# A change to a kernel

A Trainium2 kernel in raw Bass. Each change is traced through the code before it is run; then its result is given, and at the end why.

## The inputs

The reference program's inputs, by name, type and shape:

~~~text
L0_attn_x: float32 [1, 4096, 256]
L0_attn_ln_w: float32 [256]
L0_attn_ln_b: float32 [256]
L0_attn_W_in: float32 [256, 768]
L0_attn_conv_w: float32 [384, 3]
L0_attn_A: float32 [16, 16]
L0_attn_Bm: float32 [16, 384]
L0_attn_Cm: float32 [384, 16]
L0_attn_W_out: float32 [384, 256]
L0_ffn_sim_matrix: float32 [256, 16]
L0_ffn_gates: float32 [16]
L0_ffn_q_proj: float32 [16, 256, 128]
L0_ffn_k_proj: float32 [16, 256, 128]
L0_ffn_v_proj: float32 [16, 256, 128]
L0_ffn_o_proj: float32 [16, 128, 256]
L0_c: float32 [1, 256]
L0_wmod: float32 [256, 1536]
~~~

## The kernel

This version passes the check below. Parts that the changes do not touch are left out, as marked.

~~~python
from contextlib import ExitStack
import concourse.bass as bass
from concourse import mybir
F32 = mybir.dt.float32
F32R = mybir.dt.float32r
ALU = mybir.AluOpType
ACT = mybir.ActivationFunctionType
AX_X = mybir.AxisListType.X
def adaln_block_kernel(nc, x, ln_w, ln_b, w_in, conv_w, a_mat, a_mat_t, bm_t, cm_t, w_out,
                       sim, gates, q_proj, k_proj, v_proj, o_proj, cond, wmod, out):
    P = 128
    N, C = x.shape
    KC = C // P
    INNER = w_in.shape[1] // 2
    FI = INNER // P
    S = a_mat.shape[0]
    TAPS = conv_w.shape[1]
    E, _, H = q_proj.shape
    BT = 512
    TT = BT // P
    NB = N // BT
# ... lines 22 to 28 left out
    SCAN = BT.bit_length() - 1
    X2_COLS = TT * C
# ... lines 31 to 39 left out
    def wait(eng, sem, value):
        if not isinstance(value, int) or value > 0:
            eng.wait_ge(sem, value)
    class Link:
        def __init__(self, eng, sem, per):
            self.eng, self.sem, self.per, self.n, self.base = eng, sem, per, 0, 0
        def block(self, i, p):
            assert self.n in (0, self.per), (self.sem, self.n)
            self.n, self.base = 0, upto(i, p, self.per)
        def done(self, ins):
            ins.then_inc(self.sem, 1)
            self.n += 1
        def wait(self):
            self.eng.wait_ge(self.sem, self.base + self.n)
# ... lines 54 to 64 left out
    with ExitStack() as whole:
# ... lines 66 to 69 left out
        def sem(name):
            return whole.enter_context(nc.semaphore(name))
        sb = alloc(whole)
        ident = sb("ident", [P, P])
        ones_f = sb("ones_f", [P, P])
        ones_r = sb("ones_r", [1, P], F32R)
        modv = sb("modv", [P, 6, C])
# ... lines 77 to 79 left out
        ps = whole.enter_context(nc.psum_tensor("ps", [P, 8, 512], F32))
        memory = sb("memory", [P, 11 * C * TT + 768])
        taken = [0]
        def carve(shape, at=None):
            n = 1
            for d in shape:
                n *= d
            start = taken[0] if at is None else at
            taken[0] = max(taken[0], start + n)
            assert taken[0] <= memory.shape[1]
            flat = memory[:, start:start + n]
            if len(shape) == 1:
                return flat
            if len(shape) == 2:
                return flat.rearrange("p (a b) -> p a b", b=shape[1])
            return flat.rearrange("p (a b c) -> p a b c", b=shape[1], c=shape[2])
# ... lines 96 to 101 left out
        sg = carve([FI, BT])
        n2 = carve([TT, C], at=2 * X2_COLS)
        ht = carve([KC, BT], at=3 * X2_COLS)
        h2 = carve([TT, C])
        x2 = carve([TT, C])
        gy = carve([FI, BT])
        h2t = carve([KC, BT])
        wmod_at = taken[0]
        data = carve([FI, BT + TAPS - 1])
        cv = carve([FI, BT])
        wmod_ld = carve([KC, 6 * C], at=wmod_at)
        win = carve([KC, 2 * INNER], at=5 * X2_COLS)
# ... lines 114 to 120 stand in the diff
        win_hi = memory_r[:, 0:WIN_COLS].rearrange("p (k n) -> p k n", k=KC)
        win_lo = memory_r[:, WIN_COLS:2 * WIN_COLS].rearrange("p (k n) -> p k n", k=KC)
        xt_parts = memory_r[:, 2 * WIN_COLS:].rearrange("p (q l k n) -> p q l k n", q=2, l=2, k=KC)
        xt_hi = [xt_parts[:, q, 0] for q in range(2)]
        xt_lo = [xt_parts[:, q, 1] for q in range(2)]
# ... lines 126 to 131 left out
        w_hi = sb("w_hi", [P, KC, E, 3, H], F32R)
        w_lo = sb("w_lo", [P, KC, E, 3, H], F32R)
        wst = sb("wst", [P, 2, KC, 3, H])
        pad = 4 * S
        powers = sb("powers", [P, SCAN, pad + P])
# ... lines 137 to 140 left out
        sim_sq = sb("sim_sq", [P, KC, E])
        sig_gates = sb("sig_gates", [P, E])
        col_inv = sb("col_inv", [P, E])
        half_e = sb("half_e", [P, E])
        wout = sb("wout", [P, FI, C])
        cm_parts = sb("cm_parts", [3 * S, INNER], F32R)
        rank = sb("rank", [P, TT, E])
        c_col = sb("c_col", [P, KC])
        c_sig = sb("c_sig", [P, KC])
# ... lines 150 to 159 left out
        scan_s = [sb("scan_a", [P, GT]), sb("scan_b", [P, GT])]
        carry = sb("carry", [P, 1])
# ... lines 162 to 167 stand in the diff
        w_cur = sb("w_cur", [P, 2, TT, E])
        lg = sb("lg", [P, TT, E])
# ... lines 170 to 179 left out
        g_tmp = w_all[:].rearrange("p n e -> p (n e)").rearrange("p (g c) -> p g c", g=2)
        carriers = sem("carriers")
        params_in = sem("params_in")
# ... lines 183 to 189 stand in the diff
        sig_ready = sem("sig_ready")
        win_hi_ready = sem("win_hi_ready")
        cm_hi_ready = sem("cm_hi_ready")
        pre_dve = sem("pre_dve")
        sn_ready = sem("sn_ready")
# ... lines 195 to 200 stand in the diff
        col_ss = sem("col_ss")
        pow_mm = sem("pow_mm")
        pow_ready = sem("pow_ready")
# ... lines 204 to 209 left out
        ht_ready = sem("ht_ready")
        ht_lo_ready = sem("ht_lo_ready")
# ... lines 212 to 216 left out
        csig_ready = sem("csig_ready")
        u_ready = sem("u_ready")
        r_ready = sem("r_ready")
        bu_mm = sem("bu_mm")
        bu_ready = sem("bu_ready")
# ... lines 222 to 263 left out
        win_free = sem("win_free")
        STEPS = TT * E
# ... lines 266 to 280 stand in the diff
        def apart(eng):
            eng.sem_inc(carriers, 1)
        def pw_m(k, shift=0):
            return powers[:, k, pad - S * shift:pad - S * shift + P]
        with nc.Block() as block:
# ... lines 286 to 296 stand in the diff
                    (simt, sim.rearrange("(k p) e -> p k e", p=P)),
                    (sig_gates[:], gates.rearrange("(a e) -> a e", a=1).to_broadcast([P, E])),
# ... lines 299 to 302 left out
                assert len(params) == N_PARAMS
                for dst, src in params:
                    sp.dma_start(dst, src).then_inc(params_in, 16)
                sp.wait_ge(zeroed, 1)
                for g in range(NB):
# ... lines 308 to 319 stand in the diff
                    sp.dma_start(scan_s[0][:], bu_dram[bass.ds(i * 2 + p, 1)].rearrange("a p t -> p (a t)")
                                 ).then_inc(scan_in, 16)
                def states_round(i, p):
# ... lines 323 to 328 left out
                    for n, l in enumerate((0, 1, 0)):
                        sp.dma_start(st_parts[n * S:(n + 1) * S, :].bitcast(F32).rearrange("s (g t) -> s g t", g=NB),
                                     st_dram[l, bass.ds(i * 2 + p, 1)].rearrange("a (g s) t -> s (a g) t", s=S)
                                     ).then_inc(st_in, 16)
                def x2_store(i, p):
                    sp.wait_ge(x2_ready, upto(i, p, 1, 1))
                    sp.dma_start(tok_view(x2_dram)[:, tiles(i, p, 0, TT), :], x2).then_inc(x2_out, 16)
# ... lines 336 to 356 stand in the diff
                    if ahead >= 1:
                        states_round(*following(i, p))
                        x2_store(*following(i, p))
                    if ahead >= 2:
                        scan_load(i + 1, p)
                    if ahead == 0:
                        for g in range(NB):
                            if g == 0:
# ... lines 365 to 369 left out
                                sp.wait_ge(u_ready, NB)
# ... lines 371 to 386 left out
            def _(pool):
                nc.gpsimd.memset(powers_t, 0.0)
                nc.gpsimd.memset(powers[:], 0.0).then_inc(zeroed, 1)
# ... lines 390 to 392 left out
                nc.gpsimd.memset(ones_f[:], 1.0).then_inc(pool_const, 1)
                pool.wait_ge(pool_const, 1)
                nc.gpsimd.affine_select(out=ident[:], in_=ones_f[:], compare_op=ALU.is_equal, fill=0.0, base=0,
                                        pattern=[[1, P]], channel_multiplier=-1).then_inc(pool_const, 1)
                for e in range(E):
                    ins = nc.gpsimd.memset(rank[:, :, e], float(E - e))
                ins.then_inc(pool_const, 1)
                pool.wait_ge(col_ss, 1)
                nc.gpsimd.tensor_tensor(col_inv[:], col_inv[:], half_e[:], ALU.pow).then_inc(col_inv_ready, 1)
# ... lines 402 to 411 left out
                def low_hidden(i, p):
                    pool.wait_ge(ht_ready, upto(i, p, 1, 1))
                    nc.gpsimd.tensor_tensor(xt_lo[1 - p], ht, xt_hi[1 - p].bitcast(F32), ALU.subtract
                                            ).then_inc(ht_lo_ready, 1)
# ... lines 416 to 421 left out
                def residual(i, p):
                    pool.wait_ge(n2_ready, upto(i, p, 1, 1))
                    ga = modv[:, 2:3, :].to_broadcast([P, TT, C])
                    nc.gpsimd.tensor_tensor(hb, hb, ga, ALU.mult).then_inc(h_scaled, 1)
# ... lines 426 to 428 left out
                    nc.gpsimd.tensor_tensor(x2, xt, hb, ALU.add).then_inc(r_ready, 1)
                def conv_out(i, p):
                    pool.wait_ge(csig_ready, upto(i, p, 1, 1))
                    nc.gpsimd.tensor_tensor(sg, sg, cv, ALU.mult).then_inc(u_ready, 1)
                def row_norms(i, p):
# ... lines 434 to 436 left out
                    link_b.done(nc.gpsimd.tensor_scalar(sumsq[:], sumsq[:], 1e-24, None, ALU.max))
                    link_b.wait()
                    nc.gpsimd.tensor_tensor(inv_norm[:], sumsq[:], minus_half[:], ALU.pow
                                            ).then_inc(inv_norm_ready, 1)
                    pool.wait_ge(h2t_ready, upto(i, p, 1, 1))
# ... lines 442 to 451 stand in the diff
                        low_hidden(*a)
                    second_norm(*c)
                    row_norms(*c)
                    if ahead >= 2:
                        conv_out(*a)
                        residual(*a)
                pieces(2, (0, 0), (0, 1))
                def slot(i, p, ahead):
                    if ahead:
                        pieces(ahead, following(i, p), (i + 1, p))
# ... lines 462 to 478 stand in the diff
                    for k in range(KC):
                        nc.scalar.activation(ht[:, k], ps[:, X1 + k, :], ACT.Identity,
                                             bias=lnb[:, k:k + 1], scale=lnw[:, k:k + 1])
                        ins = nc.scalar.activation(xt_hi[1 - p][:, k], ps[:, X1 + k, :], ACT.Identity,
                                                   bias=lnb[:, k:k + 1], scale=lnw[:, k:k + 1])
                    ins.then_inc(ht_ready, 1)
                def project_out(i, p, first=False):
                    wait(act, conv_ready, upto(i, p, 1, 0))
                    wait(act, u_ready, upto(i, p, 1, 0))
                    if first:
                        act.wait_ge(mod_mm, 1)
                        nc.scalar.mul(data[:, :, 0:TAPS - 1], ident[:, 0:FI * (TAPS - 1)].rearrange(
                            "p (f j) -> p f j", f=FI), 0.0)
                    else:
                        nc.scalar.copy(data[:, :, 0:TAPS - 1], data[:, :, BT:BT + TAPS - 1]).then_inc(halo_ready, 1)
                        act.wait_ge(halo_ready, upto(i, p, 1, 0))
                    for f in range(2 * FI):
                        act.wait_ge(proj_mm, upto(i, p, 2 * FI, f + 1))
                        src = ps[:, X0 + (f + 2) % 3, :]
                        if f < FI:
                            nc.scalar.copy(data[:, f, TAPS - 1:], src)
                            nc.scalar.mul(cv[:, f], src, cw[:, f, TAPS - 1:TAPS]).then_inc(proj_evac, 1)
                        else:
                            if f == FI:
                                wait(act, out_mm, upto(i, p, 1, 0))
                            nc.scalar.activation(gy[:, f - FI], src, ACT.Sigmoid).then_inc(proj_evac, 1)
                def conv_sigmoid(i, p):
                    act.wait_ge(conv_ready, upto(i, p, 1, 1))
                    wait(act, bu_mm, upto(i, p, 1, 0))
                    act.wait_ge(ht_lo_ready, upto(i, p, 1, 1))
                    nc.scalar.activation(sg, cv, ACT.Sigmoid).then_inc(csig_ready, 1)
                def bu_store(i, p):
                    act.wait_ge(bu_mm, upto(i, p, 1, 1))
                    wait(act, bu_out, upto(i, p, 16, 0))
                    nc.scalar.copy(bu[:], ps[0:S, X1, :]).then_inc(bu_ready, 1)
                    act.wait_ge(bu_ready, upto(i, p, 1, 1))
# ... lines 515 to 524 left out
                def x_parts(i, p):
# ... lines 526 to 530 left out
                    if not (isinstance(i, int) and 2 * i + p == NB - 1):
                        act.wait_ge(proj_mm, upto(i, p, 2 * FI, 4 * FI))
                    nc.scalar.copy(xt_hi[p], src).then_inc(h2t_ready, 1)
                def exp(i, p):
                    act.wait_ge(shifted_ready, upto(i, p, 1, 1))
                    nc.scalar.activation(shifted[:], shifted[:], ACT.Exp).then_inc(exp_ready, 1)
                def evacuate(i, p, t):
                    act.wait_ge(qk_mm, upto(i, p, TT, t + 1))
                    wait(act, qk_out[t % 2], upto(i, p, 16 * TT // 2, 16 * (t // 2)))
                    nc.scalar.copy(qk_st[:, t % 2], ps[:, QK_BANK, 0:2 * P].rearrange("p (a n) -> p a n", a=2)
                                   ).then_inc(qk_ready, 1)
                    act.wait_ge(qk_ready, upto(i, p, TT, t + 1))
# ... lines 543 to 555 stand in the diff
                    tile(0)
                    if ahead >= 2:
                        project_out(*a)
                    tile(1)
                    row_squares(*c)
# ... lines 561 to 571 stand in the diff
                    else:
                        act.wait_ge(q_in, 16)
                        act.wait_ge(moe_mm, (NB - 1) * STEPS)
                        nc.scalar.copy(q_hi[:, 0], q_st[:, 0]).then_inc(q_hi_ready, 1)
                        for t in range(TT):
                            for g in (2 * t, 2 * t + 1):
                                if g < NB - 1:
                                    act.wait_ge(kv_in[g], 32)
                                    nc.scalar.copy(k_hi[:, g * BT:(g + 1) * BT], k_t[:, g * BT:(g + 1) * BT]
# ... lines 581 to 583 left out
                            act.wait_ge(qk_out[n], 16 * NB * TT // 2)
                            act.wait_ge(v_out[n], 16 * NB * TT // 2)
# ... lines 586 to 642 stand in the diff
                        ins = nc.vector.bn_stats(bst[:, n, t], src[:, t])
                    chain.done(ins)
# ... lines 645 to 663 left out
                def norm_piece(n, i, p):
                    if n == 0:
                        link.block(i, p)
                        dve.wait_ge(x_in, upto(i, p, 16, 16))
                        stats(xt, 0, link).then_inc(mv_ready, 1)
                    elif n == 1:
                        wait(dve, r_ready, upto(i, p, 1, 0))
                        dve.wait_ge(mv_ready, upto(i, p, 2, 1))
                        link.done(modulate(hb, xt, 0, 1))
                    elif n == 2:
                        link.wait()
                        dve.wait_ge(rs_ready, upto(i, p, 2, 1))
                        link.done(shift(hb, 0, 0))
                    elif n == 3:
                        link.wait()
                        stats(hb, 1, link).then_inc(mv_ready, 1)
                    else:
                        wait(dve, bu_mm, upto(i, p, 1, 0))
                        dve.wait_ge(rs_ready, upto(i, p, 2, 2))
                        normalize(n2, hb, 1).then_inc(n2_ready, 1)
                def conv_piece(j, i, p):
                    if j == 0:
                        taps.block(i, p)
                        dve.wait_ge(proj_evac, upto(i, p, 2 * FI, FI))
                    else:
                        taps.wait()
                    for f in range(FI):
                        ins = nc.vector.scalar_tensor_tensor(out=cv[:, f], in0=data[:, f, j:j + BT],
                                                             scalar=cw[:, f, j:j + 1], in1=cv[:, f],
                                                             op0=ALU.mult, op1=ALU.add)
                    if j < TAPS - 2:
                        taps.done(ins)
                    else:
                        ins.then_inc(conv_ready, 1)
# ... lines 698 to 702 left out
                def scan_step(k, i, p):
                    if k == 0 and isinstance(i, int) and i == 0 and p == 0:
                        dve.wait_ge(scan_in, 16)
                    dve.wait_ge(scan_mm, upto(i, p, SCAN, k + 1))
                    tt(scan_s[(k + 1) % 2][:], scan_s[k % 2][:], ps[:, X0, (k % 2) * GT:(k % 2 + 1) * GT], ALU.add
                       ).then_inc(scan_add, 1)
                def state_parts(i, p):
                    dve.wait_ge(scan_add, upto(i, p, SCAN, SCAN))
                    wait(dve, st_out, upto(i, p, 32, 0))
                    nc.vector.tensor_copy(s_parts[:, 0], scan_s[SCAN % 2][:]).then_inc(s_hi_ready, 1)
# ... lines 713 to 715 left out
                def gate_times_y(i, p):
                    dve.wait_ge(y_mm, upto(i, p, 1, 1))
                    dve.wait_ge(proj_evac, upto(i, p, 2 * FI, 2 * FI))
                    tt(gy, gy, ps[:, X0:X0 + FI, :], ALU.mult).then_inc(gy_ready, 1)
# ... lines 720 to 722 left out
                def x2_piece(n, i, p):
                    if n == 0:
# ... lines 725 to 727 left out
                        tt(x2, x2, out_ps, ALU.add).then_inc(x2_ready, 1)
# ... lines 729 to 750 left out
                def route_piece(n, i, p):
# ... lines 752 to 766 left out
                    elif n == 2:
                        link.wait()
                        tt(shifted[:], gated[:], wide(g_max[:]), ALU.subtract).then_inc(shifted_ready, 1)
# ... lines 770 to 815 left out
                NORM_PIECES, X2_PIECES, ROUTE_PIECES = 5, 5, 11
                def piece(n, kind, c, a, ahead):
# ... lines 818 to 825 left out
                    elif kind == "x2":
                        x2_piece(n, *c)
                    elif kind == "route":
                        route_piece(n, *c)
                def max_piece(n):
# ... lines 831 to 868 stand in the diff
                    for s in range(STEPS):
                        t, e = divmod(s, E)
                        dve.wait_ge(moe_mm, upto(i, p, STEPS, s + 1))
                        src, w, dst = ps[:, s % MOE_BANKS, 0:H3], w_cur[:, p, t, e:e + 1], acc[:, t % 2]
                        if e == 0:
                            wait(dve, qk_mm, upto(i, p, TT, t - 1))
                            wait(dve, v_out[t % 2], upto(i, p, 16 * TT // 2, 16 * (t // 2)))
                            ts(dst, src, w, None, ALU.mult).then_inc(moe_acc, 1)
                        else:
                            dve.wait_ge(moe_acc, upto(i, p, STEPS, s))
                            nc.vector.scalar_tensor_tensor(out=dst, in0=src, scalar=w, in1=dst,
                                                           op0=ALU.mult, op1=ALU.add).then_inc(moe_acc, 1)
                        if ahead:
# ... lines 882 to 888 left out
                            if s >= DVE_ROUTE and s - DVE_ROUTE < ROUTE_PIECES:
                                route_piece(s - DVE_ROUTE, *c)
                        elif s >= MAX_FROM and (s - MAX_FROM) % 2 == 1 and (s - MAX_FROM) // 2 < MAX_EARLY:
                            max_piece((s - MAX_FROM) // 2)
# ... lines 893 to 909 stand in the diff
                        for t in range(TT):
                            ins = nc.tensor.transpose(ps[:, X1 + k, t * P:(t + 1) * P],
                                                      n2[:, t, k * P:(k + 1) * P], ident[:])
                    ins.then_inc(n2_transposed, 1)
                def project(f, i, p):
                    if f == 0:
                        pe.wait_ge(ht_lo_ready, upto(i, p, 1, 1))
                        wait(pe, x2_ready, upto(i, p, 1, 0))
                    wait(pe, proj_evac, upto(i, p, 2 * FI, f - 2))
# ... lines 919 to 924 left out
                def input_term(i, p):
                    pe.wait_ge(u_ready, upto(i, p, 1, 1))
                    pe.wait_ge(proj_evac, upto(i, p, 2 * FI, 2 * FI))
# ... lines 928 to 932 left out
                def carry_piece(i, p):
                    pe.wait_ge(w_ready, upto(i, p, 1, 0))
                    pe.wait_ge(s_parts_ready, upto(i, p, 1, 0))
                    nc.tensor.matmul(ps[0:S, X0, P:P + 1], powers[:, 0, pad + P - S:pad + P],
                                     scan_s[SCAN % 2][:, GT - 1:GT], start=True, stop=True).then_inc(carry_mm, 1)
                def scan_piece(k, i, p, first=False):
                    d = 1 << k
                    if k:
                        pe.wait_ge(scan_add, upto(i, p, SCAN, k))
# ... lines 942 to 952 left out
                def y_piece(i, p, ahead):
                    pe.wait_ge(st_in, upto(i, p, 48, 48))
                    pe.wait_ge(bu_ready, upto(i, p, 1, 1))
                    if ahead >= 2:
                        pe.wait_ge(ht_ready, upto(i, p, 1, 2))
# ... lines 958 to 969 left out
                def h2_transposes(i, p):
                    pe.wait_ge(h2_ready, upto(i, p, 1, 1))
                    if not (isinstance(i, int) and 2 * i + p == NB - 1):
                        pe.wait_ge(proj_evac, upto(i, p, 2 * FI, 4 * FI))
# ... lines 974 to 985 left out
                def qk_transposes(i, p, t):
# ... lines 987 to 989 left out
                    nc.tensor.transpose(ps[:, QK_BANK, P:2 * P], acc[:, t % 2, H:2 * H], ident[:]).then_inc(qk_mm, 1)
                def max_piece(n):
# ... lines 992 to 995 left out
                    if n >= 2:
# ... lines 997 to 1019 stand in the diff
                out_piece(0, 0)
                for f in range(2 * FI):
# ... lines 1022 to 1026 left out
                pe.wait_ge(w_lo_ready, E)
                def slot(i, p, ahead):
                    c, a = following(i, p), (i + 1, p)
                    pe.wait_ge(xlo_ready, upto(i, p, 1, 1))
                    for s in range(STEPS):
                        t, e = divmod(s, E)
                        wait(pe, moe_acc, upto(i, p, STEPS, s - MOE_BANKS + 1))
                        rows = slice(t * P, (t + 1) * P)
                        for k in range(KC):
                            for n, (x_part, w_part) in enumerate(((xt_hi, w_hi), (xt_hi, w_lo), (xt_lo, w_hi))):
                                ins = nc.tensor.matmul(
                                    ps[:, s % MOE_BANKS, 0:H3], x_part[p][:, k, rows],
# ... lines 1039 to 1045 stand in the diff
                                carry_piece(*c)
                            if s in SCAN_AT:
                                scan_piece(SCAN_AT[s], *c)
                            if s == PE_Y:
                                y_piece(*c, ahead)
# ... lines 1051 to 1133 left out
        with nc.Block() as block:
# ... lines 1135 to 1153 left out
            def _(pool):
                def finish_tile(i, p, t):
                    pool.wait_ge(y_acc, upto(i, p, TT * E, (t + 1) * E))
                    wait(pool, out_done[t % 2], upto(i, p, 16 * TT // 2, 16 * (t // 2)))
                    nc.gpsimd.tensor_tensor(yo[:, t % 2], y[:, t % 2], modv[:, 5], ALU.mult).then_inc(yo_scaled, 1)
# ... lines 1159 to 1161 left out
                    nc.gpsimd.tensor_tensor(yo[:, t % 2], yo[:, t % 2], x2b[:, t], ALU.add).then_inc(yo_ready, 1)
# ... lines 1163 to 1182 left out
            def _(act):
# ... lines 1184 to 1186 left out
                def split_q(i, p):
                    act.wait_ge(q_in, upto(i, p, 16, 16))
                    nc.scalar.copy(q_hi[:, p], q_st[:, p]).then_inc(q_hi_ready, 1)
                def split_v(g):
                    act.wait_ge(kv_in[g], 32)
                    nc.scalar.copy(v_hi[:, g * TT:(g + 1) * TT], v_all[:, g * TT:(g + 1) * TT]).then_inc(v_hi_ready, 1)
                def max_row(i, p):
                    act.wait_ge(neg_mm, upto(i, p, 1, 1))
                    nc.scalar.copy(neg_row[:, p], ps[0:1, NEG_BANK, :]).then_inc(neg_row_ready, 1)
                def start():
                    last_keys = slice(N - BT, N)
                    act.wait_ge(kv_in[NB - 1], 32)
                    nc.scalar.copy(k_hi[:, last_keys], k_t[:, last_keys]).then_inc(k_hi_ready, 1)
# ... lines 1200 to 1203 left out
                def body(i, p, first, last):
                    more = not last and not (isinstance(i, int) and i == NB // 2 - 1)
                    for j in range(NT):
# ... lines 1207 to 1212 left out
                        if first and O_FROM <= j < O_FROM + E // 2:
                            pair = slice(2 * (j - O_FROM), 2 * (j - O_FROM) + 2)
                            nc.scalar.copy(o_hi[:, pair], o_stage[:, pair]).then_inc(o_hi_ready, 1)
# ... lines 1216 to 1228 left out
                    nc.scalar.copy(ot_hi[:, p], ps[:, O_BANK + p, :]).then_inc(ot_hi_ready, 1)
# ... lines 1230 to 1233 left out
            def _(dve):
# ... lines 1235 to 1272 left out
                def low_part(i, p, j):
                    dve.wait_ge(p_hi_ready, upto(i, p, NT, j + 1))
                    wait(dve, pv_mm, upto(i, p, NT, j - PB + 1))
                    nc.vector.tensor_tensor(p_lo[:, j % PB], pf[:, j % PB], p_hi[:, j % PB].bitcast(F32),
                                            ALU.subtract).then_inc(p_lo_ready, 1)
                def accumulate(i, p, j):
                    t, pair = divmod(j, PAIRS)
                    dve.wait_ge(o_mm, upto(i, p, NT, j + 1))
                    for n in range(2):
                        e = 2 * pair + n
                        src, w = ps[:, Y_BANK + j % 2, n * C:(n + 1) * C], w_out_s[:, p, t, e:e + 1]
                        if e == 0:
                            wait(dve, yo_ready, upto(i, p, TT, t - 1))
                            nc.vector.tensor_scalar(y[:, t % 2], src, w, None, ALU.mult).then_inc(y_acc, 1)
# ... lines 1287 to 1423 left out
~~~

## The check

Each version is built for the chip and then run in the instruction-level simulator with its race detector on. The run must end, and the outputs must be finite and agree with the reference within bounds. A version can fail by a data race, a semaphore race, a deadlock, NaN or inf, wrong values, a read of memory that it has not written, or a refusal by the build. The simulator fills memory that was never written with NaN and refuses most reads of bytes that still belong to an earlier tile.

## Change 1, to the kernel above

~~~diff
--- before.py
+++ after.py
@@ -114,7 +114,8 @@
         cm_ld = carve([INNER], at=4 * X2_COLS)[0:3 * S]
         c_bc = carve([KC, P], at=4 * X2_COLS + INNER)
         simt = carve([KC, E], at=4 * X2_COLS + INNER + KC * P)
-        powers_t = carve([2, P], at=6 * X2_COLS + FI * BT)
+        powers_t = carve([2, P], at=4 * X2_COLS + INNER + KC * P + KC * E)
+        w_third = carve([KC, 3, H], at=6 * X2_COLS + FI * BT)
         assert 2 * N <= taken[0]
         memory_r = sb("memory_r", [P, 4 * INNER * KC + 4 * KC * BT], F32R)
         WIN_COLS, XT_COLS = KC * 2 * INNER, KC * BT
@@ -162,6 +163,7 @@
         s_parts = sb("s_parts", [P, 2, GT], F32R)
         st_parts = sb("st_parts", [3 * S, BT], F32R)
         bu = sb("bu", [S, BT])
+        w_staged = [wst[:, 0], wst[:, 1], w_third]
         w_stage = wst[:].rearrange("p a k t h -> p (a k t h)")
         acc = w_stage[:, 0:2 * H3].rearrange("p (a n) -> p a n", a=2)
         qk_st = w_stage[:, 2 * H3:2 * H3 + 4 * P].rearrange("p (a b n) -> p a b n", a=2, b=2)
@@ -183,7 +185,9 @@
         zeroed = sem("zeroed")
         a_in = sem("a_in")
         x_in = sem("x_in")
-        w_in_sem = [sem("w_in0"), sem("w_in1")]
+        cond_in = sem("cond_in")
+        wmod_in = sem("wmod_in")
+        w_in_sem = [sem(f"w_in{n}") for n in range(3)]
         w_hi_ready = sem("w_hi_ready")
         w_lo_ready = sem("w_lo_ready")
         pool_const = sem("pool_const")
@@ -195,6 +199,7 @@
         wout_ready = sem("wout_ready")
         col_inv_ready = sem("col_inv_ready")
         mod_mm = sem("mod_mm")
+        mod_copied = sem("mod_copied")
         mod_ready = sem("mod_ready")
         parts_ready = sem("parts_ready")
         colnorm_mm = sem("colnorm_mm")
@@ -266,15 +271,16 @@
         MOE_BANKS, QK_BANK = 4, 7
         X0, X1, X2 = 4, 5, 6
         DVE_A, DVE_B, POOL_A, POOL_B = 4, 23, 2, 2
-        DVE_ROUTE = 45
-        N_PARAMS = 13
+        DVE_ROUTE = 46
+        N_PARAMS = 11
+        W_BUFS = len(w_staged)
         MAX_FROM, MAX_EARLY = 6, TT * (KG - 1)
         SCAN_AT = {1 + 2 * k: k for k in range(SCAN)}
-        PE_TRANSPOSE_N2, PE_Y, PE_OUT, PE_PROJECT, PE_TRANSPOSE_H2, PE_LOGITS, PE_BU = 19, 22, 26, 30, 39, 43, 48
+        PE_TRANSPOSE_N2, PE_Y, PE_OUT, PE_PROJECT, PE_TRANSPOSE_H2, PE_LOGITS, PE_BU = 19, 24, 27, 31, 40, 44, 49
         DVE_PIECES = {
             0: ("carry", 0), 2: ("norm", 0), 6: ("norm", 1), 9: ("norm", 2), 12: ("norm", 3), 15: ("norm", 4),
-            23: ("gate", 0), 28: ("x2", 0), 30: ("x2", 1), 32: ("x2", 2), 33: ("x2", 3), 36: ("x2", 4),
-            34: ("conv", 0), 38: ("conv", 1),
+            24: ("gate", 0), 29: ("x2", 0), 31: ("x2", 1), 33: ("x2", 2), 34: ("x2", 3), 37: ("x2", 4),
+            35: ("conv", 0), 39: ("conv", 1),
         }
         def tiles(i, p, t=0, n=1):
             return bass.ds(i * (2 * TT) + p * TT + t, n)
@@ -286,11 +292,11 @@
             @block.sync
             def _(sp):
                 xv = tok_view(x)
+                sp.dma_start(c_col[:], cond).then_inc(cond_in, 16)
                 sp.dma_start(xt, xv[:, 0:TT, :]).then_inc(x_in, 16)
+                sp.dma_start(wmod_ld, wmod.rearrange("(k p) n -> p k n", p=P)).then_inc(wmod_in, 16)
                 cm_rows = [(cm_ld[n * S:(n + 1) * S, :], cm_t) for n in range(3)]
                 params = [
-                    (c_col[:], cond),
-                    (wmod_ld, wmod.rearrange("(k p) n -> p k n", p=P)),
                     (lnw[:], ln_w),
                     (lnb[:], ln_b),
                     (win, w_in.rearrange("(k p) n -> p k n", p=P)),
@@ -308,12 +314,13 @@
                     rows = slice(S * g, S * g + S)
                     sp.dma_start(powers[rows, 0, pad + S * g:pad + S * g + S], a_mat_t).then_inc(a_in, 16)
                     sp.dma_start(powers_t[rows, 0, S * g:S * g + S], a_mat).then_inc(a_in, 16)
-                def load_w(e):
-                    if e >= 2:
-                        sp.wait_ge(w_lo_ready, e - 1)
-                    for t, proj in enumerate((q_proj, k_proj, v_proj)):
-                        sp.dma_start(wst[:, e % 2, :, t], proj[e].rearrange("(k p) h -> p k h", p=P)
-                                     ).then_inc(w_in_sem[e % 2], 16)
+                def load_w(e0, e1):
+                    for e in range(e0, e1):
+                        if e >= W_BUFS:
+                            sp.wait_ge(w_lo_ready, e - W_BUFS + 1)
+                        for t, proj in enumerate((q_proj, k_proj, v_proj)):
+                            sp.dma_start(w_staged[e % W_BUFS][:, :, t], proj[e].rearrange("(k p) h -> p k h", p=P)
+                                         ).then_inc(w_in_sem[e % W_BUFS], 16)
                 def scan_load(i, p):
                     sp.wait_ge(bu_out, upto(i, p, 16, 16))
                     wait(sp, s_parts_ready, upto(i, p, 1, 0))
@@ -336,21 +343,16 @@
                 def x_load(i, p):
                     sp.wait_ge(r_ready, upto(i, p, 1, 0))
                     sp.dma_start(xt, xv[:, tiles(i, p, 0, TT), :]).then_inc(x_in, 16)
-                for e in range(4):
-                    load_w(e)
+                load_w(0, 6)
                 x_load(0, 1)
-                for e in range(4, 6):
-                    load_w(e)
+                load_w(6, 9)
                 scan_load(0, 0)
+                load_w(9, 12)
                 states_round(0, 0)
-                for e in range(6, 9):
-                    load_w(e)
+                load_w(12, 15)
                 x2_store(0, 0)
-                for e in range(9, 12):
-                    load_w(e)
+                load_w(15, E)
                 scan_load(0, 1)
-                for e in range(12, E):
-                    load_w(e)
                 def slot(i, p, ahead):
                     if ahead >= 2:
                         x_load(i + 1, p)
@@ -442,10 +444,9 @@
                     nc.gpsimd.tensor_tensor(xt_lo[p], h2t, xt_hi[p].bitcast(F32), ALU.subtract
                                             ).then_inc(xlo_ready, 1)
                 first_norms(0, 0)
-                low_hidden(0, 0)
                 pool.wait_ge(win_free, 1)
+                pool.wait_ge(mod_ready, 1)
                 residual(0, 0)
-                conv_out(0, 0)
                 def pieces(ahead, c, a):
                     if ahead >= 2:
                         first_norms(*a)
@@ -462,17 +463,21 @@
                 slots(pool, slot)
             @block.scalar
             def _(act):
+                act.wait_ge(cond_in, 16)
+                nc.scalar.activation(c_sig[:], c_col[:], ACT.Sigmoid).then_inc(sig_ready, 1)
+                act.wait_ge(pool_const, 2)
+                nc.scalar.copy(ones_r[:], ones_f[0:1, :])
                 act.wait_ge(params_in, 16 * N_PARAMS)
-                nc.scalar.activation(c_sig[:], c_col[:], ACT.Sigmoid).then_inc(sig_ready, 1)
-                nc.scalar.activation(sig_gates[:], sig_gates[:], ACT.Sigmoid).then_inc(sig_ready, 1)
+                nc.scalar.activation(sig_gates[:], sig_gates[:], ACT.Sigmoid)
                 nc.scalar.copy(win_hi, win).then_inc(win_hi_ready, 1)
                 nc.scalar.copy(cm_parts[:], cm_ld).then_inc(cm_hi_ready, 1)
-                act.wait_ge(pool_const, 1)
-                nc.scalar.copy(ones_r[:], ones_f[0:1, :])
+                act.wait_ge(mod_mm, 1)
+                nc.scalar.copy(modv[:, 3], ps[:, X1, C:2 * C])
+                nc.scalar.copy(modv[:, 2], ps[:, X1, 0:C]).then_inc(mod_copied, 1)
                 def split_w(e0, e1):
                     for e in range(e0, e1):
-                        act.wait_ge(w_in_sem[e % 2], 16 * 3 * (e // 2 + 1))
-                        nc.scalar.copy(w_hi[:, :, e], wst[:, e % 2]).then_inc(w_hi_ready, 1)
+                        act.wait_ge(w_in_sem[e % W_BUFS], 16 * 3 * (e // W_BUFS + 1))
+                        nc.scalar.copy(w_hi[:, :, e], w_staged[e % W_BUFS]).then_inc(w_hi_ready, 1)
                 def hidden(i, p):
                     act.wait_ge(n2_transposed, upto(i, p, 1, 1))
                     wait(act, moe_mm, upto(i, p, STEPS, -2 * STEPS))
@@ -543,13 +548,13 @@
                     cols = bass.ds(i * (2 * BT) + p * BT + t * P, P)
                     act.dma_start(qk_dram[:, :, cols], qk_st[:, t % 2]).then_inc(qk_out[t % 2], 16)
                     act.dma_start(v_dram[cols, :], acc[:, t % 2, 2 * H:]).then_inc(v_out[t % 2], 16)
-                act.wait_ge(pool_const, 2)
-                split_w(0, 1)
+                split_w(0, 3)
                 hidden(0, 0)
                 project_out(0, 0, first=True)
                 conv_sigmoid(0, 0)
-                split_w(1, 4)
+                split_w(3, 6)
                 bu_store(0, 0)
+                split_w(6, 9)
                 def pieces(ahead, c, a, tile):
                     if ahead >= 2:
                         hidden(*a)
@@ -561,11 +566,16 @@
                     x_parts(*c)
                     if ahead >= 2:
                         conv_sigmoid(*a)
+                    exp(*c)
+                    if ahead >= 2:
                         bu_store(*a)
-                    exp(*c)
                     tile(2)
                     tile(3)
-                pieces(2, (0, 0), (0, 1), lambda t: split_w(4 + 3 * t, 7 + 3 * t))
+                def more_weights(t):
+                    split_w(9 + 3 * t, min(12 + 3 * t, E))
+                    if t == 1:
+                        act.wait_ge(w_lo_ready, 15)
+                pieces(2, (0, 0), (0, 1), more_weights)
                 def slot(i, p, ahead):
                     if ahead:
                         pieces(ahead, following(i, p), (i + 1, p), lambda t: evacuate(i, p, t))
@@ -586,57 +596,13 @@
                 slots(act, slot)
             @block.vector
             def _(dve):
-                pre = Link(dve, pre_dve, 0)
-                dve.wait_ge(params_in, 16 * N_PARAMS)
-                dve.wait_ge(sig_ready, 1)
-                pre.done(nc.vector.tensor_tensor(c_sig[:], c_sig[:], c_col[:], ALU.mult))
-                pre.wait()
-                for k in range(KC):
-                    ins = nc.vector.tensor_copy(c_bc[:, k, :], c_sig[:, k:k + 1].to_broadcast([P, P]))
-                pre.done(ins)
-                pre.done(nc.vector.tensor_tensor(sim_sq[:], simt, simt, ALU.mult))
-                dve.wait_ge(a_in, 16 * 2 * NB)
-                dve.wait_ge(pool_const, 2)
-                for blk in (powers[:, 0, pad:], powers_t[:, 0]):
-                    ins = nc.vector.tensor_tensor(blk, blk, ident[:], ALU.add)
-                ins.then_inc(pow_ready, 1)
-                dve.wait_ge(mod_mm, 1)
-                mod_ps = ps[:, X0:X0 + 3, :].rearrange("p b (h n) -> p (b h) n", h=2)
-                nc.vector.tensor_copy(modv[:, 0], mod_ps[:, 0])
-                nc.vector.tensor_scalar(modv[:, 1], mod_ps[:, 1], 1.0, None, ALU.add)
-                nc.vector.tensor_copy(modv[:, 3], mod_ps[:, 3])
-                nc.vector.tensor_scalar(modv[:, 4], mod_ps[:, 4], 1.0, None, ALU.add)
-                for n, g in enumerate((2, 5)):
-                    nc.vector.tensor_copy(modv[:, g], mod_ps[:, g])
-                    ins = nc.vector.tensor_scalar(g_tmp[:, n], mod_ps[:, g], 0.0, 2.0, ALU.is_ge, ALU.mult)
-                pre.done(ins)
-                pre.wait()
-                for n, g in enumerate((2, 5)):
-                    nc.vector.scalar_tensor_tensor(out=modv[:, g], in0=modv[:, g], scalar=-1.0,
-                                                   in1=modv[:, g], op0=ALU.mult, op1=ALU.max)
-                    ins = nc.vector.tensor_scalar(g_tmp[:, n], g_tmp[:, n], -1.0, None, ALU.add)
-                pre.done(ins)
-                pre.wait()
-                for n, g in enumerate((2, 5)):
-                    ins = nc.vector.scalar_tensor_tensor(out=modv[:, g], in0=modv[:, g], scalar=0.25,
-                                                         in1=g_tmp[:, n], op0=ALU.max, op1=ALU.mult)
-                ins.then_inc(mod_ready, 1)
-                dve.wait_ge(colnorm_mm, 1)
-                nc.vector.tensor_scalar(col_inv[:], ps[:, QK_BANK, 0:E], 1e-24, None, ALU.max).then_inc(col_ss, 1)
-                dve.wait_ge(win_hi_ready, 1)
-                nc.vector.tensor_tensor(win_lo, win, win_hi.bitcast(F32), ALU.subtract).then_inc(win_free, 1)
-                dve.wait_ge(cm_hi_ready, 1)
-                third = slice(2 * S, 3 * S)
-                nc.vector.tensor_tensor(cm_parts[third, :], cm_ld[third, :], cm_parts[third, :].bitcast(F32),
-                                        ALU.subtract).then_inc(parts_ready, 1)
-                dve.wait_ge(mod_ready, 1)
                 link, more = Link(dve, dve_a, DVE_A), Link(dve, dve_b, DVE_B)
                 taps = Link(dve, conv_link, TAPS - 2)
                 tt, tr, ts = nc.vector.tensor_tensor, nc.vector.tensor_reduce, nc.vector.tensor_scalar
                 def split_w(e0, e1):
                     for e in range(e0, e1):
                         dve.wait_ge(w_hi_ready, e + 1)
-                        tt(w_lo[:, :, e], wst[:, e % 2], w_hi[:, :, e].bitcast(F32), ALU.subtract
+                        tt(w_lo[:, :, e], w_staged[e % W_BUFS], w_hi[:, :, e].bitcast(F32), ALU.subtract
                            ).then_inc(w_lo_ready, 1)
                 def stats(src, n, chain):
                     for t in range(TT):
@@ -831,38 +797,95 @@
                     g, t = divmod(n, TT)
                     dve.wait_ge(max_mm, n + 1)
                     tr(mx[:, t, g:g + 1], ps[:, X0 + n % 2, :], AX_X, ALU.max).then_inc(max_red, 1)
-                for n in range(NORM_PIECES):
-                    norm_piece(n, 0, 0)
+                def pow_copy(k):
+                    dve.wait_ge(pow_mm, k)
+                    nc.vector.tensor_copy(powers[:, k, pad:], ps[:, QK_BANK, 0:P])
+                    nc.vector.tensor_copy(powers_t[:, k % 2], ps[:, QK_BANK, P:2 * P]).then_inc(pow_ready, 1)
+                pre = Link(dve, pre_dve, 0)
+                norm_piece(0, 0, 0)
+                dve.wait_ge(sig_ready, 1)
+                pre.done(tt(c_sig[:], c_sig[:], c_col[:], ALU.mult))
+                pre.wait()
+                for k in range(KC):
+                    ins = nc.vector.tensor_copy(c_bc[:, k, :], c_sig[:, k:k + 1].to_broadcast([P, P]))
+                pre.done(ins)
+                dve.wait_ge(a_in, 16 * 2 * NB)
+                dve.wait_ge(pool_const, 2)
+                for blk in (powers[:, 0, pad:], powers_t[:, 0]):
+                    ins = tt(blk, blk, ident[:], ALU.add)
+                ins.then_inc(pow_ready, 1)
+                dve.wait_ge(params_in, 16 * N_PARAMS)
+                pre.done(tt(sim_sq[:], simt, simt, ALU.mult))
+                dve.wait_ge(mod_mm, 1)
+                ts(modv[:, 1], ps[:, X0, C:2 * C], 1.0, None, ALU.add)
+                nc.vector.tensor_copy(modv[:, 0], ps[:, X0, 0:C])
+                nc.vector.tensor_copy(modv[:, 5], ps[:, X2, C:2 * C])
+                pre.done(ts(modv[:, 4], ps[:, X2, 0:C], 1.0, None, ALU.add))
+                pre.wait()
+                norm_piece(1, 0, 0)
+                dve.wait_ge(colnorm_mm, 1)
+                ts(col_inv[:], ps[:, QK_BANK, 0:E], 1e-24, None, ALU.max).then_inc(col_ss, 1)
+                norm_piece(2, 0, 0)
+                pow_copy(1)
+                norm_piece(3, 0, 0)
+                pow_copy(2)
+                dve.wait_ge(win_hi_ready, 1)
+                tt(win_lo, win, win_hi.bitcast(F32), ALU.subtract).then_inc(win_free, 1)
+                norm_piece(4, 0, 0)
+                for k in range(3, 6):
+                    pow_copy(k)
+                dve.wait_ge(ht_ready, 1)
+                tt(xt_lo[1], ht, xt_hi[1].bitcast(F32), ALU.subtract).then_inc(ht_lo_ready, 1)
+                dve.wait_ge(mod_copied, 1)
+                for n, g in enumerate((2, 5)):
+                    ins = ts(g_tmp[:, n], modv[:, g], 0.0, 2.0, ALU.is_ge, ALU.mult)
+                pre.done(ins)
+                pre.wait()
+                for n, g in enumerate((2, 5)):
+                    nc.vector.scalar_tensor_tensor(out=modv[:, g], in0=modv[:, g], scalar=-1.0,
+                                                   in1=modv[:, g], op0=ALU.mult, op1=ALU.max)
+                    ins = ts(g_tmp[:, n], g_tmp[:, n], -1.0, None, ALU.add)
+                pre.done(ins)
+                pre.wait()
+                for n, g in enumerate((2, 5)):
+                    ins = nc.vector.scalar_tensor_tensor(out=modv[:, g], in0=modv[:, g], scalar=0.25,
+                                                         in1=g_tmp[:, n], op0=ALU.max, op1=ALU.mult)
+                ins.then_inc(mod_ready, 1)
+                split_w(0, 3)
+                for n in range(TAPS - 1):
+                    conv_piece(n, 0, 0)
+                for k in range(6, SCAN):
+                    pow_copy(k)
+                dve.wait_ge(csig_ready, 1)
+                tt(sg, sg, cv, ALU.mult).then_inc(u_ready, 1)
+                dve.wait_ge(cm_hi_ready, 1)
+                third = slice(2 * S, 3 * S)
+                tt(cm_parts[third, :], cm_ld[third, :], cm_parts[third, :].bitcast(F32), ALU.subtract
+                   ).then_inc(parts_ready, 1)
+                dve.wait_ge(mod_ready, 1)
                 tt(wout[:], wout[:], modv[:, 2:3, :].to_broadcast([P, FI, C]), ALU.mult).then_inc(wout_ready, 1)
                 dve.wait_ge(col_inv_ready, 1)
                 for k in range(KC):
                     ins = tt(sn[:, k], simt[:, k], col_inv[:], ALU.mult)
                 ins.then_inc(sn_ready, 1)
-                for k in range(1, SCAN):
-                    dve.wait_ge(pow_mm, k)
-                    nc.vector.tensor_copy(powers[:, k, pad:], ps[:, QK_BANK, 0:P])
-                    nc.vector.tensor_copy(powers_t[:, k % 2], ps[:, QK_BANK, P:2 * P]).then_inc(pow_ready, 1)
-                split_w(0, 1)
-                for n in range(TAPS - 1):
-                    conv_piece(n, 0, 0)
-                split_w(1, 4)
-                norm_piece(0, 0, 1)
-                norm_piece(1, 0, 1)
+                for n in range(NORM_PIECES):
+                    norm_piece(n, 0, 1)
+                    if n == 0:
+                        split_w(3, 6)
+                split_w(6, 9)
                 for k in range(SCAN):
                     scan_step(k, 0, 0)
                 state_parts(0, 0)
-                for n in range(2, NORM_PIECES):
-                    norm_piece(n, 0, 1)
+                split_w(9, 12)
                 gate_times_y(0, 0)
-                split_w(4, 7)
                 for n in range(X2_PIECES):
                     x2_piece(n, 0, 0)
                 for n in range(TAPS - 1):
                     conv_piece(n, 0, 1)
-                split_w(7, 10)
+                split_w(12, 15)
                 for n in range(ROUTE_PIECES):
                     route_piece(n, 0, 0)
-                split_w(10, E)
+                split_w(15, E)
                 def slot(i, p, ahead):
                     c, a = following(i, p), (i + 1, p)
                     dve.wait_ge(w_ready, upto(i, p, 1, 1))
@@ -893,17 +916,23 @@
                 slots(dve, slot)
             @block.tensor
             def _(pe):
-                pe.wait_ge(pre_dve, 3)
+                pe.wait_ge(pre_dve, 2)
+                pe.wait_ge(wmod_in, 16)
                 for b in range(3):
                     for k in range(KC):
                         ins = nc.tensor.matmul(ps[:, X0 + b, :], c_bc[:, k, :], wmod_ld[:, k, b * BT:(b + 1) * BT],
                                                start=(k == 0), stop=(k == KC - 1))
                 ins.then_inc(mod_mm, 1)
-                pe.wait_ge(pool_const, 2)
+                pe.wait_ge(pre_dve, 3)
                 for k in range(KC):
                     ins = nc.tensor.matmul(ps[:, QK_BANK, 0:E], ones_f[:], sim_sq[:, k, :],
                                            start=(k == 0), stop=(k == KC - 1))
                 ins.then_inc(colnorm_mm, 1)
+                def next_power(k):
+                    pe.wait_ge(pow_ready, k)
+                    m, mt = powers[:, k - 1, pad:], powers_t[:, (k - 1) % 2]
+                    nc.tensor.matmul(ps[:, QK_BANK, 0:P], mt, m, start=True, stop=True)
+                    nc.tensor.matmul(ps[:, QK_BANK, P:2 * P], m, mt, start=True, stop=True).then_inc(pow_mm, 1)
                 def n2_transposes(i, p):
                     pe.wait_ge(n2_ready, upto(i, p, 1, 1))
                     for k in range(KC):
@@ -997,23 +1026,24 @@
                         pe.wait_ge(max_red, n - 1)
                     nc.tensor.matmul(ps[:, X0 + n % 2, :], q_hi[:, 0, t * P:(t + 1) * P], k_hi[:, g * BT:(g + 1) * BT],
                                      start=True, stop=True).then_inc(max_mm, 1)
-                pe.wait_ge(mod_ready, 1)
+                pe.wait_ge(col_ss, 1)
+                for k in range(1, 3):
+                    next_power(k)
+                pe.wait_ge(mod_copied, 1)
                 n2_transposes(0, 0)
+                for k in range(3, 6):
+                    next_power(k)
                 pe.wait_ge(win_free, 1)
                 for f in range(2 * FI):
                     project(f, 0, 0)
-                pe.wait_ge(col_ss, 1)
-                for k in range(1, SCAN):
-                    pe.wait_ge(pow_ready, k)
-                    m, mt = powers[:, k - 1, pad:], powers_t[:, (k - 1) % 2]
-                    nc.tensor.matmul(ps[:, QK_BANK, 0:P], mt, m, start=True, stop=True)
-                    nc.tensor.matmul(ps[:, QK_BANK, P:2 * P], m, mt, start=True, stop=True).then_inc(pow_mm, 1)
+                for k in range(6, SCAN):
+                    next_power(k)
                 input_term(0, 0)
+                pe.wait_ge(bu_ready, 1)
+                n2_transposes(0, 1)
                 pe.wait_ge(pow_ready, SCAN)
                 for k in range(SCAN):
                     scan_piece(k, 0, 0, first=True)
-                pe.wait_ge(bu_ready, 1)
-                n2_transposes(0, 1)
                 pe.wait_ge(parts_ready, 1)
                 pe.wait_ge(wout_ready, 1)
                 y_piece(0, 0, 2)
@@ -1039,7 +1069,7 @@
                                     w_part[:, k, e].rearrange("p t h -> p (t h)"),
                                     start=(k == 0 and n == 0), stop=(k == KC - 1 and n == 2))
                         ins.then_inc(moe_mm, 1)
-                        if e == 2 and t:
+                        if e == 3 and t:
                             qk_transposes(i, p, t - 1)
                         if ahead:
                             if s == 0:
~~~

### Trace

**Step 1. Hunks in order.**
- Carve: `powers_t` moves to `4*X2_COLS + INNER + KC*P + KC*E`. `w_third` takes `6*X2_COLS + FI*BT`.
- `w_staged` has three buffers. New semaphores are `cond_in`, `wmod_in`, a third `w_in` and `mod_copied`.
- `N_PARAMS` goes 13 to 11, and the slot positions of PE and DVE pieces shift by one or two.
- SP: early loads of `c_col` and `wmod_ld`, `load_w(e0, e1)`, new prologue order.
- Pool: first `low_hidden` and `conv_out` are dropped, and a `mod_ready` wait is added.
- ACT: `c_sig` comes first, `modv` 2 and 3 are copied from bank X1, `split_w` ranges change, `exp` precedes `bu_store`, and a `w_lo_ready` 15 wait is added.
- DVE: the setup is interleaved with norm pieces. It takes over `xt_lo[1]` and `sg*cv`.
- PE: powers are split into 1-2, 3-5 and 6-8. `n2_transposes(0, 1)` moves before the scan. The qk transposes move from `e == 2` to `e == 3`.

**Step 2. Sizes.** Three 512-column banks hold `6*C`, so C=256 and KC=2. BT=512, TT=4, X2_COLS=1024 and SCAN=9. The 768 columns and `acc` fit H=128. The pieces fit E=16, STEPS=64 and FI=3. These last values are inferred.

**Step 3. Does the new `powers_t` overlap live setup data?** `cm_ld` is 4096..4480, `c_bc` 4480..4736, `simt` 4736..4768, `powers_t` 4768..5024 and `win` starts at 5120. They are disjoint. If two carves precede `sg`, as `at=2 * X2_COLS` suggests, `h2` is 4096..5120 and lies over them. `h2` is first written around `x2_piece`. By then DVE has passed `pow_copy(8)` (`pow_mm` 8, the last PE read), `sn` and the `cm_parts` subtraction. No overlap in time.

**Step 4. Does `w_third` (7680..8448) collide with `h2t` (7680..8704)?** It holds e = 2, 5, 8, 11, 14. ACT writes `h2t` in `x_parts(0, 0)`, after `more_weights(1)`, which ends with `act.wait_ge(w_lo_ready, 15)`. The fifteenth increment is the low split of e=14. Expert 15 uses slot 0. That wait closes the alias. `more_weights(2)` splits 15..16, and `more_weights(3)` has range 18..16, empty.

**Step 5. Weight rotation.** e=3 waits `w_lo_ready` 1, e=4 waits 2, e=14 waits 12, e=15 waits 13. ACT waits 48 for e=0..2, 96 for e=3 and 288 for e=15. Each buffer's next three DMAs issue only after its low split, hence after the previous full count, so no partial increments mix. DVE's `w_hi_ready` waits are `e + 1`.

**Step 6. Setup semaphores.** `pre_dve` reaches 1 at `c_sig`, 2 at `c_bc`, 3 at `sim_sq` and 4 at `modv[:, 4]`. PE waits 2 plus `wmod_in` 16 for the mod matmuls, then 3 for colnorm. The removed PE wait on `pool_const` is covered, since DVE passed `pool_const` 2 before increment 3. DVE reads `c_col` after `sig_ready` 1, which follows `cond_in` 16. Thirteen parameters minus two moved is 11.

**Step 7. PSUM of the modulation.** Bank 4 holds vectors 0,1, bank 5 holds 2,3, bank 6 holds 4,5. DVE reads banks 4 and 6, ACT reads 5, so no two readers share a bank. `n2_transposes(0, 0)` writes 5 and 6 after `mod_copied` (ACT done) and `n2_ready` (after DVE's reads). `project` f=1 uses bank 4 later still. The Trainium skill says different engines on one bank and quadrant collide, reads included; these waits keep them apart.

**Step 8. Do `modv` readers have their data?** Norm pieces read vectors 0 and 1 after `pre.wait()` at 4. The gate arithmetic on 2 and 5 waits `mod_copied` and the same link. Later readings of 3 follow `mod_copied`, which is on the later ACT copy; the skill describes ACT as strict FIFO, and the kernel's `ins.then_inc` idiom uses that order. Pool's `residual` waits `mod_ready`.

**Step 9. Power chain.** PE waits `col_ss`, then runs k=1,2. `pow_copy(1)` gives `pow_ready` 2 and `pow_copy(2)` gives 3, matching `next_power(3)`. DVE reaches `pow_copy(3)` after `norm_piece(4)`, which releases PE's transposes. `next_power(6)` waits 6, given by `pow_copy(5)`. The last total is 9 = SCAN. Bank 7 is rewritten only after its copy.

**Step 10. Pool cycle?** Pool waits `col_ss` before `first_norms`. DVE issues `col_ss` before `norm_piece(2)` needs `rs_ready`. `win_free` and `mod_ready` depend on nothing from `residual`. No cycle appears.

**Step 11. Work moved to DVE.** `xt_lo[1]` waits `ht_ready` 1, and index 1 equals `1 - p`. `sg*cv` waits `csig_ready` 1, which follows `conv_ready` 1. Could increments from DVE and Pool mix on `ht_lo_ready` or `u_ready`? Pool's first `low_hidden(0, 1)` waits `ht_ready` 2, behind PE's project that waited `ht_lo_ready` 1. Pool's `conv_out(0, 1)` waits `csig_ready` 2, behind `bu_mm` 1, whose matmul waited `u_ready` 1. Both are ordered.

**Step 12. Prologue progress.** `split_w(0, 3)` on DVE frees loads 3..5, and then SP reaches `x_load(0, 1)`, released by `r_ready` 1. `norm_piece(0, 0, 1)` runs, then splits 3..6 free loads 6..8, then ACT's `split_w(6, 9)` passes. `norm_piece(4, 0, 1)` waits `bu_mm` 1, already met. `n2_transposes(0, 1)` writes bank 5 after `bu_ready` 1 and bank 6 after `proj_evac` 4. `scan_load(0, 0)` precedes `load_w(9, 12)`, whose waits 7..9 come from DVE's `split_w(6, 9)` before the scan. Loads 12..14 wait 10..12, from `split_w(9, 12)` after `state_parts`, so `states_round` is not blocked. ACT's wait for 15 needs conv (0,1), fed by the earlier `project_out`. Nothing circular.

**Step 13. `exp` before `bu_store`.** `exp` needs `shifted_ready`, hence logits, at PE 44. `bu_mm` comes at 49. In the prologue the PE lines are left out; no printed line makes logits depend on `bu_ready` of the later block.

**Step 14. Slot positions.** A DVE piece at d may wait for PE at q ≤ d+4, and a PE piece at q for DVE at d ≤ q. Gate 24/Y 24, gate 24/out 27, x2 29/out 27, project 31/x2 29, h2 transposes 40/x2 37 and route 46/logits 44 all hold. Route ends at 56. At `e == 3` PE has already waited `moe_acc` 16t for the finished tile. `tile(1)` evacuates after PE step 35, before DVE needs `v_out[1]` at step 48.

**Step 15. Removed `sig_ready` increment.** Printed waits ask only for 1. `sig_gates` readers on DVE come after `win_hi_ready`, which follows on ACT. The route lines are left out.

**Step 16. Weighing.** No fault follows from printed lines. The riskiest access is the e=14 load into `w_third` beneath `h2t`, closed by `act.wait_ge(w_lo_ready, 15)`. The remaining risk is in left-out lines. The version is expected to pass.

Verdict before the run: it passes the check (chance of passing: 82 in 100).

### Result

The version passed the check.

## Why change 1 passed

A near version failed with a data race:

~~~text
PsumBankConflict: PSUM bank conflict (core 0): Activation READ(ps) and the earlier DVE READ(ps) both use PSUM bank 6, partitions 0-31, and nothing orders them: the earlier instruction is DVE instruction #17 and engine Activation is only synchronized with DVE instructions through #11.
Prior Instruction I-1916 : DVE TensorScalarPtr out=[dt.float32@modv_set+1024:[[1536, 128], [1, 256]]] in=[dt.float32@ps_set+3072:[[4096, 128], [1, 256]], 1] op0=AluOpType.add reverse0=False op1=AluOpType.bypass reverse1=False apply_transpose=False is_tensor_scalar_addr=False is_scalar_tensor_tensor=False is_tensor_tensor_scan=False negate_second_output=False  update:S[pre_dve]++1
[cut]
~~~

From that version to this one:

~~~diff
--- before.py
+++ after.py
@@ -474,6 +474,5 @@
                 act.wait_ge(mod_mm, 1)
                 nc.scalar.copy(modv[:, 3], ps[:, X1, C:2 * C])
-                nc.scalar.copy(modv[:, 2], ps[:, X1, 0:C])
-                nc.scalar.copy(modv[:, 5], ps[:, X2, C:2 * C]).then_inc(mod_copied, 1)
+                nc.scalar.copy(modv[:, 2], ps[:, X1, 0:C]).then_inc(mod_copied, 1)
                 def split_w(e0, e1):
                     for e in range(e0, e1):
@@ -821,4 +820,5 @@
                 ts(modv[:, 1], ps[:, X0, C:2 * C], 1.0, None, ALU.add)
                 nc.vector.tensor_copy(modv[:, 0], ps[:, X0, 0:C])
+                nc.vector.tensor_copy(modv[:, 5], ps[:, X2, C:2 * C])
                 pre.done(ts(modv[:, 4], ps[:, X2, 0:C], 1.0, None, ALU.add))
                 pre.wait()
~~~

The place most easily broken is the reading out of the modulation product. The passing kernel had DVE alone read banks 4, 5 and 6. The change splits this between two engines that wait only for `mod_mm`, so their reads are unordered against each other. It holds because the split follows the banks. ACT reads only `ps[:, X1, C:2 * C]` and `ps[:, X1, 0:C]` (bank 5). DVE reads `ps[:, X0, ...]` (bank 4) and `ps[:, X2, ...]` (bank 6).

The near version gave `modv[:, 5]` to ACT, from `ps[:, X2, C:2 * C]`. The message names the other side: a DVE read at `ps_set+3072`, which is 6 × 512, written to `modv_set+1024`, that is `modv[:, 4]`. The two halves of bank 6 are disjoint columns, and both accesses are reads. The message still calls them a conflict, and the Trainium skill's PSUM page says that reads against reads on one bank and quadrant collide. The line `nc.vector.tensor_copy(modv[:, 5], ps[:, X2, C:2 * C])` keeps both halves on DVE.

Reuse is ordered too. PE waits for `mod_copied`, and for `n2_ready` inside `n2_transposes(0, 0)`, before it overwrites banks 5 and 6.

The trace in hindsight. The forecast was right. Step 7 decided it: it assigned each modulation bank to one reading engine and named the collision rule for reads. Step 16 nevertheless ranked another access as riskiest; the near run shows that the bank split was a real hazard. The message's row of 1536 elements confirms 6 × 256, so C=256 in step 2. Steps resting on left-out lines include step 3 for the two carves before `sg` and for the first write of `h2`, step 4 for the write of `h2t` in `x_parts`, step 10 for the norms on Pool, step 13 for the logits, and step 15 for the readers of `sig_gates`. The pass settles those doubts for the simulator's run and check; a chip is not run.

To carry over. When PSUM evacuation is divided between ACT and DVE with no wait between them, list the bank of every read and give each bank × quadrant to one engine, even where both only read and the columns are disjoint.
